# A change to a kernel

A Trainium2 kernel in Tile for eight cores. Each change is traced through the code before it is run; then its result is given, and at the end why.

## The inputs

From the reference program:

~~~python
kernel_name = 'mk_adj_preln_d2_adj_512_a20f2c'
~~~

The reference program's inputs, by name, type and shape, before any split over the cores:

~~~text
x: bfloat16 [4096, 512]
adj: bfloat16 [4096, 4096]
L0_gnn_W_Q: bfloat16 [512, 512]
L0_gnn_W_K: bfloat16 [512, 512]
L0_gnn_W_V: bfloat16 [512, 512]
L1_gnn_kernels: bfloat16 [8, 512, 64]
L1_gnn_attn_self: bfloat16 [8, 64]
L1_gnn_attn_neigh: bfloat16 [8, 64]
L1_gnn_biases: bfloat16 [8, 64]
~~~

## The kernel

This version passes the check below.

~~~python
import math
import concourse.bass as bass
import concourse.tile as tile
from concourse import mybir
from concourse.masks import make_identity
F32 = mybir.dt.float32
BF = mybir.dt.bfloat16
I16 = mybir.dt.int16
AF = mybir.ActivationFunctionType
OP = mybir.AluOpType
AX = mybir.AxisListType
PSUM = bass.MemoryType.PSUM
N, D, H, F = 4096, 512, 8, 64
R = 512
NT = 4
MT = 32
W65 = F + 1
FE = H * W65
PW = FE + 128
GROUPS = [list(range(8))]
LN_EPS = 1e-5
EPS = float(2.0**-52)
C_ERF = 4.0 / math.sqrt(math.pi)
def input_shard_spec():
    return {"x": (("core_a", "core_b", "hbm"), None), "adj": (("core_a", "core_b", "hbm"), None)}
def kernel(tc, ins, outs):
    nc = tc.nc
    x, adj = ins["x"], ins["adj"]
    wq, wk, wv = ins["L0_gnn_W_Q"], ins["L0_gnn_W_K"], ins["L0_gnn_W_V"]
    kern, a_self, a_neigh, bias = (
        ins["L1_gnn_kernels"], ins["L1_gnn_attn_self"], ins["L1_gnn_attn_neigh"], ins["L1_gnn_biases"],
    )
    out = outs[0]
    GATHER = "R p f -> S p R f"
    ENG = {mybir.EngineType.PE, mybir.EngineType.Activation, mybir.EngineType.DVE}
    PB = 8 * PW * 2
    HB = 24 * 1024
    EB = HB + 32 * 1024
    NB = EB + 16 * 1024
    GB = NB + 32 * 1024
    MB = GB + 4096
    BANK = 2048
    EH = 4
    with (
        tc.tile_pool(name="keep", bufs=1) as keep,
        tc.tile_pool(name="keep_a", bufs=1) as keep_a,
        tc.tile_pool(name="wk0", bufs=2) as wk0,
        tc.tile_pool(name="ps", bufs=1, space=PSUM) as ps,
    ):
        order = tc.manual_schedule(engines=ENG)
        order.__enter__()
        xl = [keep.tile([128, D], BF, name=f"xl{t}") for t in range(NT)]
        for t in range(NT):
            (nc.sync, nc.scalar)[t % 2].dma_start(out=xl[t][:], in_=x[t * 128:(t + 1) * 128, :])
        identb = keep.tile([128, 128], BF, name="identb")
        identf = keep.tile([128, 128], F32, name="identf")
        eps_t = keep.tile([128, 2], F32, name="eps_t")
        mhalf = keep.tile([128, 2], F32, name="mhalf")
        nc.vector.memset(eps_t[:], LN_EPS)
        nc.vector.memset(mhalf[:], -0.5)
        zeros = keep_a.tile([128, 512], BF, name="zeros", offset=MB + 8192)
        nc.vector.memset(zeros[:], 0.0)
        make_identity(nc, identf[:])
        nc.vector.tensor_copy(identb[:], identf[:])
        wq_s = keep_a.tile([128, 4, D], BF, name="wq_s", offset=0)
        wk_s = keep_a.tile([128, 4, D], BF, name="wk_s", offset=4096)
        wkT = keep_a.tile([128, 4, D], BF, name="wkT", offset=8192)
        hqT = keep_a.tile([128, 4, R], BF, name="hqT", offset=12288)
        hTl = keep_a.tile([128, 4, 4, 128], BF, name="hTl", offset=16384)
        hl = keep_a.tile([128, 4, D], BF, name="hl", offset=20480)
        hTp = [keep_a.tile([128, 8, 4, 128], BF, name=f"hTp{c}", offset=HB + c * 8192) for c in range(NT)]
        hnp = [keep_a.tile([128, 8, D], BF, name=f"hnp{c}", offset=NB + c * 8192) for c in range(NT)]
        gT = keep_a.tile([128, 4, R], BF, name="gT", offset=GB)
        x2 = keep.tile([128, NT, D], F32, name="x2")
        pays = [keep.tile([128, PW], BF, name=f"pay{t}") for t in range(NT)]
        biasb = keep.tile([128, H * F], BF, name="biasb")
        idx = keep.tile([128, 1], F32, name="idx")
        idn = keep.tile([128, 1], F32, name="idn")
        hidx = keep.tile([128, H], F32, name="hidx")
        selS = keep.tile([128, H], F32, name="selS")
        selN = keep.tile([128, H], F32, name="selN")
        cS = keep.tile([128, 1], F32, name="cS")
        cN = keep.tile([128, 1], F32, name="cN")
        split = keep.tile([96, R], BF, name="split")
        kcat = keep.tile([128, 4, H, F], BF, name="kcat")
        w96 = keep.tile([128, 4, 96], F32, name="w96")
        wv_s = keep.tile([128, 4, D], BF, name="wv_s")
        def ln_scalars(srcs):
            n = len(srcs)
            st = wk0.tile([128, n, 6], F32, name="st")
            mv = wk0.tile([128, n, 2], F32, name="mv")
            rs = wk0.tile([128, n], F32, name="rs")
            ve = wk0.tile([128, n], F32, name="ve")
            nm = wk0.tile([128, n], F32, name="nm")
            for i, src in enumerate(srcs):
                nc.vector.bn_stats(st[:, i, :], src)
                nc.vector.bn_aggr(mv[:, i, :], st[:, i, :])
            nc.gpsimd.tensor_tensor(ve[:], mv[:, :, 1], eps_t[:, 0:n], op=OP.add)
            nc.gpsimd.tensor_tensor(rs[:], ve[:], mhalf[:, 0:n], op=OP.pow)
            if n == 1:
                nc.gpsimd.tensor_scalar(nm[:], mv[:, :, 0], rs[:, 0:1], -1.0, op0=OP.mult, op1=OP.mult)
            else:
                nc.vector.scalar_tensor_tensor(nm[:], mv[:, :, 0], -1.0, rs[:], op0=OP.mult, op1=OP.mult)
            return [(rs[:, i:i + 1], nm[:, i:i + 1]) for i in range(n)]
        def weave(order, **gens):
            for ch in order.replace(" ", ""):
                if ch == "c":
                    with tc.high_priority():
                        next(gens[ch], None)
                else:
                    next(gens[ch], None)
        def pt_tile():
            return ps.tile([128, 8, 128], BF, name="pt", bufs=2, offset=0)
        nc.sync.dma_start(out=wk_s[:], in_=wk[:, :].rearrange("(k p) d -> p k d", p=128))
        nc.sync.dma_start(out=wq_s[:], in_=wq[:, :].rearrange("(k p) d -> p k d", p=128))
        def load_adj(t):
            adjs.append(wk0.tile([128, N], BF, name="adjt", bufs=2))
            nc.sync.dma_start(out=adjs[t][:], in_=adj[t * 128:(t + 1) * 128, :])
        att = keep_a.tile([128, 2, H * F], BF, name="att", offset=MB)
        adjs = [wk0.tile([128, N], BF, name="adjt", bufs=2)]
        nc.sync.dma_start(out=adjs[0][:], in_=adj[0:128, :])
        def wk_tr(d):
            pt = pt_tile()
            for i in range(4):
                nc.tensor.transpose(pt[:, i, :], wk_s[:, i, d * 128:(d + 1) * 128], identb[:])
            nc.scalar.copy(wkT[:, d, :], pt[:, 0:4, :].rearrange("p a b -> p (a b)"))
        for k in range(4):
            nc.sync.dma_start(
                out=kcat[:, k, :, :], in_=kern[:, k * 128:(k + 1) * 128, :].rearrange("h p f -> p h f"))
        for i, a in enumerate((a_self, a_neigh)):
            nc.sync.dma_start(
                out=att[:, i, :], in_=a[:, :].flatten().unsqueeze(0).to_broadcast([128, H * F]))
        def warm(n):
            pw = ps.tile([128, 512], F32, name="warm", offset=7 * BANK)
            for _ in range(n):
                nc.tensor.matmul(pw[:], zeros[:, 0:128], zeros[:], start=True, stop=True)
        warm(13)
        lns = ln_scalars([xl[0][:], xl[1][:]]) + ln_scalars([xl[2][:], xl[3][:]])
        for t in range(NT):
            rs, nm = lns[t]
            nc.scalar.activation(hl[:, t, :], xl[t][:], AF.Relu, bias=nm, scale=rs)
        for t in range(NT):
            pt = pt_tile()
            for k in range(4):
                nc.tensor.transpose(pt[:, k, :], hl[:, t, k * 128:(k + 1) * 128], identb[:])
            nc.vector.tensor_copy(hTl[:, t, :, :], pt[:, 0:4, :])
            warm(2)
            if t == 1:
                wk_tr(0)
        wk_tr(1)
        wk_tr(2)
        wk_tr(3)
        with tc.collective(
            replica_groups=GROUPS, shared_outs=[a[:] for a in (*hTp, *hnp)], sems=8) as cc:
            for c in range(NT):
                cc.remote_dma_broadcast_einops(
                    hTp[c][:].rearrange("p r k n -> p r (k n)"), hTl[:, c, :, :].rearrange("p k n -> p (k n)"),
                    remote_sem=cc.sems[c], repeat=GATHER)
            for c in range(NT):
                cc.remote_dma_broadcast_einops(hnp[c][:], hl[:, c, :], remote_sem=cc.sems[4 + c], repeat=GATHER)
            for c in range(NT):
                cc.wait_inc(cc.sems[c], 16, acquire=[hTp[c][:]])
            for c in range(NT):
                cc.wait_inc(cc.sems[4 + c], 16, acquire=[hnp[c][:]])
        def prep():
            nc.gpsimd.iota(
                idx[:], pattern=[[0, 1]], base=0, channel_multiplier=1, allow_small_or_imprecise_dtypes=True)
            nc.gpsimd.iota(
                hidx[:], pattern=[[1, H]], base=0, channel_multiplier=0, allow_small_or_imprecise_dtypes=True)
            for b in (32, 64):
                nc.vector.tensor_scalar(idx[b:b + 32, :], idx[b:b + 32, :], float(-b), None, op0=OP.add)
            nc.vector.tensor_scalar(idn[:], idx[:], -8.0, None, op0=OP.add)
            nc.vector.tensor_scalar(selS[:], hidx[:], idx[:, 0:1], None, op0=OP.is_equal)
            nc.vector.tensor_scalar(selN[:], hidx[:], idn[:, 0:1], None, op0=OP.is_equal)
            nc.vector.tensor_reduce(cS[:], selS[:], axis=AX.X, op=OP.add)
            nc.vector.tensor_reduce(cN[:], selN[:], axis=AX.X, op=OP.add, negate=True)
            nc.gpsimd.memset(w96[:], 0.0)
            yield
            for k in range(4):
                for i in range(2):
                    pr = keep_a.tile([128, H, F], F32, name="pr", offset=MB + 2048, bufs=2)
                    nc.gpsimd.tensor_tensor(
                        pr[:], kcat[:, k, :, :], att[:, i, :].rearrange("p (h f) -> p h f", f=F), op=OP.mult)
                    nc.vector.tensor_reduce(w96[:, k, i * 8:i * 8 + 8], pr[:], axis=AX.X, op=OP.add)
                nc.gpsimd.tensor_copy(w96[:, k, 32:48], w96[:, k, 0:16])
                nc.gpsimd.tensor_copy(w96[:, k, 64:80], w96[:, k, 0:16])
                yield
            for t in range(NT):
                nc.gpsimd.memset(pays[t][:, 0:FE], 1.0)
                nc.gpsimd.memset(pays[t][:, FE:], 0.0)
        def proj(w, src, dst):
            for d in range(4):
                pu = ps.tile([128, R], F32, name="pu", bufs=2, offset=2 * BANK)
                for k in range(4):
                    nc.tensor.matmul(pu[:], w[:, k, d * 128:(d + 1) * 128], src(k), start=k == 0, stop=k == 3)
                if d % 2 == 0:
                    nc.vector.tensor_copy(dst[:, d, :], pu[:])
                else:
                    last = nc.scalar.copy(dst[:, d, :], pu[:])
            return last
        pg = prep()
        next(pg)
        gate = proj(wq_s, lambda k: hTl[:, :, k, :], hqT)
        with tc.issue_after(gate.ins):
            adjs.append(wk0.tile([128, N], BF, name="adjt", bufs=2))
            nc.scalar.dma_start(out=adjs[1][:], in_=adj[128:256, :])
            nc.scalar.dma_start(out=wv_s[:], in_=wv[:, :].rearrange("(k p) d -> p k d", p=128))
            nc.scalar.dma_start(
                out=biasb[:], in_=bias[:, :].flatten().unsqueeze(0).to_broadcast([128, H * F]))
        proj(wkT, lambda k: hqT[:, k, :], gT)
        maskT = keep_a.tile([128, MT, R], BF, name="maskT", offset=MB)
        def masks(t):
            av = adjs[t][:].rearrange("p (r q) -> p r q", r=8)
            lo, hi = av[:, 0:4, :], av[:, 4:8, :]
            nc.vector.tensor_scalar(lo, lo, 0.0, None, op0=OP.is_gt)
            nc.vector.tensor_scalar(hi, hi, 0.0, 16.0, op0=OP.is_gt, op1=OP.mult)
            yield
            nc.vector.tensor_tensor(lo, lo, hi, op=OP.add)
            yield
            nc.vector.tensor_scalar(av[:, 2:4, :], av[:, 2:4, :], 4.0, None, op0=OP.mult)
            nc.vector.tensor_tensor(av[:, 0:2, :], av[:, 0:2, :], av[:, 2:4, :], op=OP.add)
            nc.vector.tensor_scalar(av[:, 1, :], av[:, 1, :], 2.0, None, op0=OP.mult)
            nc.vector.tensor_tensor(av[:, 0, :], av[:, 0, :], av[:, 1, :], op=OP.add)
            yield
            pt = pt_tile()
            for c in range(4):
                nc.tensor.transpose(pt[:, c, :], av[:, 0, c * 128:(c + 1) * 128], identb[:])
            packed = wk0.tile([128, 4, 128], I16, name="packed", bufs=1)
            nc.vector.tensor_copy(packed[:], pt[:, 0:4, :])
            yield
            mv = maskT[:].bitcast(I16).rearrange("p (c r) n -> p r c n", r=8)
            for r in range(8):
                nc.vector.tensor_scalar(
                    mv[:, r, :, t * 128:(t + 1) * 128], packed[:], 14 - r, 0x4000,
                    op0=OP.logical_shift_left, op1=OP.bitwise_and)
                if r in (3, 7):
                    yield
        scale = 1.0 / math.sqrt(D)
        st_ = {}
        def scores(t):
            sas = []
            mx = wk0.tile([128, 4], F32, name="mx")
            nmx = wk0.tile([128, 1], F32, name="nmx")
            sm = wk0.tile([128, 4], F32, name="sm")
            av = adjs[t][:].rearrange("p (r c n) -> p c r n", r=8, c=NT)
            st_[t] = (sas, nmx, sm, [])
            for c in range(4):
                pss = ps.tile([128, 8, 128], F32, name="pss", bufs=2, offset=4 * BANK)
                for hh in range(2):
                    for k in range(4):
                        nc.tensor.matmul(
                            pss[:, hh * 4:(hh + 1) * 4, :], gT[:, k, t * 128:(t + 1) * 128],
                            hTp[c][:, hh * 4:(hh + 1) * 4, k, :], start=k == 0, stop=k == 3)
                sa = keep_a.tile([128, 8, 128], F32, name="sa", bufs=4, offset=EB)
                sas.append(sa)
                nc.vector.tensor_tensor_reduce(
                    sa[:], pss[:], av[:, c, :, :], scale, -3.0e38, OP.mult, OP.max, mx[:, c:c + 1])
                if c == 3:
                    nc.vector.tensor_reduce(nmx[:], mx[:], axis=AX.X, op=OP.max, negate=True)
                yield
        def exp(t, c):
            sas, nmx, sm, p = st_[t]
            pc = wk0.tile([128, 8, 128], BF, name="p", bufs=4)
            p.append(pc)
            nc.scalar.activation(
                pc[:], sas[c][:], AF.Exp, bias=nmx[:, 0:1], scale=1.0, accum_out=sm[:, c:c + 1])
        def attend(t, nxt):
            p = st_[t][3]
            pu = ps.tile([128, D], F32, name="pU", offset=3 * BANK)
            st_[t] += (pu,)
            pTs = []
            def tr(c):
                pt = pt_tile()
                for r in range(8):
                    nc.tensor.transpose(pt[:, r, :], p[c][:, r, :], identb[:])
                pT = wk0.tile([128, 8, 128], BF, name="pT", bufs=3)
                nc.scalar.copy(pT[:], pt[:])
                pTs.append(pT)
            def mm(c):
                for r in range(8):
                    nc.tensor.matmul(
                        pu[:], pTs[c][:, r, :], hnp[c][:, r, :], start=c + r == 0, stop=c == 3 and r == 7)
            for c in range(5):
                if c < 4:
                    tr(c)
                    yield
                    if nxt is not None and c > 0:
                        exp(nxt, c - 1)
                if c > 0:
                    mm(c - 1)
                    yield
            if nxt is not None:
                exp(nxt, 3)
        def chain(t):
            sm, pu = st_[t][2], st_[t][4]
            rsm = wk0.tile([128, 1], F32, name="rsm")
            nc.vector.tensor_reduce(rsm[:], sm[:], axis=AX.X, op=OP.add)
            nc.vector.reciprocal(rsm[:], rsm[:])
            u = keep_a.tile([128, D], BF, name="u", offset=20736)
            nc.vector.tensor_scalar(u[:], pu[:], rsm[:, 0:1], None, op0=OP.mult)
            yield
            pt = pt_tile()
            for k in range(4):
                nc.tensor.transpose(pt[:, k, :], u[:, k * 128:(k + 1) * 128], identb[:])
            uT = keep_a.tile([128, 4, 128], BF, name="uT", offset=21760)
            nc.scalar.copy(uT[:], pt[:, 0:4, :])
            yield
            po = ps.tile([128, D], F32, name="po", offset=2 * BANK)
            for k in range(4):
                nc.tensor.matmul(po[:], uT[:, k, :], wv_s[:, k, :], start=k == 0, stop=k == 3)
            nc.vector.tensor_tensor(x2[:, t, :], po[:], xl[t][:], op=OP.add)
            ((rs, nm),) = ln_scalars([x2[:, t, :]])
            yield
            h2 = wk0.tile([128, D], F32, name="h2", bufs=1)
            nc.scalar.activation(h2[:], x2[:, t, :], AF.Relu, bias=nm, scale=rs)
            yield
            ptf = ps.tile([128, 4, 128], F32, name="ptf", offset=2 * BANK)
            for k in range(4):
                nc.tensor.transpose(ptf[:, k, :], h2[:, k * 128:(k + 1) * 128], identf[:])
            h2Tf = wk0.tile([128, 4, 128], F32, name="h2Tf", bufs=1)
            h2Tb = keep_a.tile([128, 4, 128], BF, name="h2Tb", offset=22784)
            nc.vector.tensor_copy(h2Tf[:], ptf[:])
            nc.scalar.copy(h2Tb[:], h2Tf[:])
            yield
            pa = ps.tile([96, 128], F32, name="pt", bufs=2, offset=0)
            for k in range(4):
                nc.tensor.matmul(pa[:], w96[:, k, :], h2Tf[:, k, :], start=k == 0, stop=k == 3)
            pf = ps.tile([128, D], F32, name="pf", offset=2 * BANK)
            for k in range(4):
                nc.tensor.matmul(
                    pf[:], h2Tb[:, k, :], kcat[:, k, :, :].rearrange("p h f -> p (h f)"),
                    start=k == 0, stop=k == 3)
            nc.scalar.copy(
                pays[t][:, 0:FE].rearrange("p (h w) -> p h w", w=W65)[:, :, 0:F],
                pf[:].rearrange("p (h f) -> p h f", f=F))
            sl = slice(t * 128, (t + 1) * 128)
            sp = split[:, sl]
            r1 = wk0.tile([96, 128], F32, name="r1", bufs=1)
            mid = wk0.tile([96, 128], BF, name="mid", bufs=1)
            nc.vector.tensor_copy(sp, pa[:])
            nc.vector.tensor_tensor(r1[:], pa[:], sp, op=OP.subtract)
            nc.vector.tensor_copy(mid[:], r1[:])
            nc.vector.tensor_copy(split[32:64, sl], mid[32:64, :])
            nc.vector.tensor_tensor(split[64:96, sl], r1[64:96, :], mid[64:96, :], op=OP.subtract)
            nc.vector.tensor_scalar(
                pays[t][0:96, FE:], sp, cN[0:96, 0:1], cS[0:96, 0:1], op0=OP.mult, op1=OP.add)
            yield
        pieces = [((0, 1), 0, 4), ((2, 3), 0, 4), ((4, 5), 0, 4), ((6,), 0, 4), ((7,), 0, 3), ((7,), 3, 1)]
        full = [(g, min(3, MT - g), 0, NT) for g in range(0, MT, 3)]
        late = [(0, 12, 3, 1), (12, 12, 3, 1), (24, 3, 0, NT), (27, 3, 0, NT), (30, 2, 0, NT)]
        first = [(g, 4, 0, 2) for g in range(0, 16, 4)]
        second = [(0, 8, 2, 1), (8, 8, 2, 1)] + [(g, 2, 0, 3) for g in range(16, 24, 2)]
        early = [
            [(h, *g) for h in (0, 1) for g in first] + [(h, *g) for h in range(2, EH) for g in first],
            [(h, *g) for h in range(2, EH) for g in second] + [(h, *g) for h in (0, 1) for g in second],
        ]
        accs, rsels = {}, {}
        stage, pend, fresh, nz = [], [], set(), [0]
        def rsel_for(h, lo, hi):
            if h not in rsels:
                rsels[h] = keep_a.tile([96, R], BF, name="rsel", bufs=4, offset=EB + 12288)
            nc.vector.tensor_scalar(
                rsels[h][:, lo:hi], split[:, lo:hi], selS[0:96, h:h + 1], selN[0:96, h:h + 1],
                op0=OP.mult, op1=OP.add)
        def group_z(h, j0, n, t0, nt, one_bank, first, last):
            w = nt * 128
            e = keep_a.tile([128, 3 * R], BF, name="e", bufs=3, offset=HB + 2 * PB)
            ev = e[:, 0:n * w].rearrange("p (n w) -> p n w", w=w)
            if one_bank:
                sub = 512 // w
                for i in range(0, n, sub):
                    k = min(sub, n - i)
                    z = ps.tile([128, 512], F32, name="ze", bufs=3, offset=4 * BANK)
                    for q in range(k):
                        j = j0 + i + q
                        nc.tensor.matmul(
                            z[:, q * w:(q + 1) * w], payall[j // 8][0:96, j % 8, FE:],
                            rsels[h][:, t0 * 128:t0 * 128 + w], start=True, stop=True)
                    nc.scalar.activation(
                        e[:, i * w:(i + k) * w], z[:, 0:k * w], AF.Derivative_Erf)
            else:
                z = ps.tile([128, 3 * 512], F32, name=f"z{nz[0] % 2}", offset=(4 * BANK, 0)[nz[0] % 2])
                nz[0] += 1
                zv = z[:, 0:n * w].rearrange("p (n w) -> p n w", w=w)
                zs = [z[:, i * w:(i + 1) * w] for i in range(n)]
                for i in range(n):
                    j = j0 + i
                    nc.tensor.matmul(
                        zs[i], payall[j // 8][0:96, j % 8, FE:], rsels[h][:, t0 * 128:t0 * 128 + w],
                        start=True, stop=True)
                nc.scalar.activation(ev, zv, AF.Derivative_Erf)
            stage.append((h, j0, n, t0, nt, ev, first, last))
        def group_mask():
            h, j0, n, t0, nt, ev, first, last = stage.pop(0)
            w = nt * 128
            m = keep_a.tile([128, 3 * R], BF, name="m", bufs=4, offset=EB)
            mv = m[:, 0:n * w].rearrange("p (n w) -> p n w", w=w)
            nc.vector.tensor_tensor(mv, ev, maskT[:, j0:j0 + n, t0 * 128:t0 * 128 + w], op=OP.mult)
            pend.append((h, j0, n, t0, nt, mv, first, last))
        def acc_of(h, t):
            if h < 2:
                bank, n, slot = (7, 6, h * 3 + t) if t < 3 else (3, 2, h)
            elif h < EH and not part:
                bank, n, slot = 3, 6, (h - 2) * 3 + t
            else:
                bank, n, slot = (3, 7)[h % 2], NT, t
            if bank not in accs:
                accs[bank] = ps.tile([128, n, W65], F32, name=f"acc{bank}", offset=bank * BANK)
                fresh.add(bank)
            return bank, accs[bank], slot
        def group_main():
            h, j0, n, t0, nt, mv, first, last = pend.pop(0)
            for i in range(n):
                j = j0 + i
                for q in range(nt):
                    bank, acc, slot = acc_of(h, t0 + q)
                    nc.tensor.matmul(
                        acc[:, slot, :], mv[:, i, q * 128:(q + 1) * 128],
                        payall[j // 8][:, j % 8, h * W65:(h + 1) * W65],
                        start=bank in fresh, stop=last and i == n - 1, skip_group_check=True)
                    fresh.discard(bank)
            return h if last else None
        def flush(keep_n):
            while len(stage) > min(1, keep_n):
                group_mask()
            while len(pend) > max(keep_n - 1, 0):
                done = group_main()
                if done is not None:
                    fin.append(finish(done))
            for f in list(fin):
                if next(f, 1) or keep_n == 0:
                    for _ in f:
                        pass
                    fin.remove(f)
        def finish(h):
            if h < 2:
                segs = [(accs[7][:, h * 3:h * 3 + 3, :], 0, 3), (accs[3][:, h:h + 1, :], 3, 1)]
                if h == 1:
                    accs.clear()
            else:
                acc = accs[(3, 7)[h % 2]]
                segs = [(acc[:], 0, NT)]
            if h < H - 1:
                if h != 1:
                    yield 0
                accs.pop((3, 7)[h % 2], None) if h > 1 else None
            if 2 <= h < EH:
                total = keep_a.tile([128, NT, W65], F32, name="total", offset=22784)
                nc.vector.tensor_tensor(
                    total[:, 0:3, :], acc[:, 0:3, :], part[0][:, (h - 2) * 3:(h - 1) * 3, :], op=OP.add)
                nc.vector.tensor_copy(total[:, 3, :], acc[:, 3, :])
                segs = [(total[:], 0, NT)]
                yield 0
            den = wk0.tile([128, NT], F32, name="den")
            y = keep_a.tile([128, NT, F], F32, name="y", bufs=2, offset=20736)
            hs = slice(h * F, (h + 1) * F)
            for i, (heads, p0, pn) in enumerate(pieces):
                if h not in heads:
                    continue
                dst = mine[i][:, :, heads.index(h), :]
                ps_, pe = p0, p0 + pn
                if h == H - 1:
                    segs = [(acc[:, ps_:pe, :], ps_, pn)]
                for a, t, n in segs:
                    nc.vector.tensor_scalar(den[:, t:t + n], a[:, :, F], EPS * C_ERF, None, op0=OP.add)
                nc.vector.reciprocal(den[:, ps_:pe], den[:, ps_:pe])
                if h not in (1, H - 1):
                    yield 0
                if pn == 1:
                    nc.vector.scalar_tensor_tensor(
                        y[:, ps_, :], acc[:, ps_, 0:F], den[:, ps_:pe], biasb[:, hs], op0=OP.mult, op1=OP.add)
                else:
                    for a, t, n in segs:
                        nc.vector.tensor_tensor(
                            y[:, t:t + n, :], a[:, :, 0:F], den[:, t:t + n].unsqueeze(2).to_broadcast([128, n, F]),
                            op=OP.mult)
                    if h != H - 1:
                        yield 0
                    nc.vector.tensor_tensor(
                        y[:, ps_:pe, :], y[:, ps_:pe, :], biasb[:, hs].unsqueeze(1).to_broadcast([128, pn, F]),
                        op=OP.add)
                    if h != H - 1:
                        yield 0
                nc.vector.scalar_tensor_tensor(
                    dst, y[:, ps_:pe, :], 0.0, x2[:, ps_:pe, hs], op0=OP.max, op1=OP.add)
                if h == heads[-1]:
                    ship(i)
                while h == H - 1 and not closing:
                    yield 0
        s0, s1, s2, s3 = (scores(t) for t in range(4))
        m0, m1, m2, m3 = (masks(t) for t in range(4))
        a0, a1, a2, a3 = attend(0, 1), attend(1, 2), attend(2, 3), attend(3, None)
        c0, c1, c2, c3 = (chain(t) for t in range(4))
        weave("sspspsp", s=s0, p=pg)
        for c in range(4):
            exp(0, c)
        weave("sspmsmp", s=s1, m=m0, p=pg)
        weave("ttstmttm", t=a0, s=s1, m=m0)
        load_adj(2)
        weave("tmtmnttn", t=a0, m=m0, n=m1)
        order.__exit__(None, None, None)
        weave("cscscsttcs", s=s2, c=c0, t=a1)
        weave("tnctnt", t=a1, c=c0, n=m1)
        load_adj(3)
        weave("tncttntt", t=a1, c=c0, n=m1)
        weave("cscscsttcs", s=s3, c=c1, t=a2)
        payall = [
            keep_a.tile([128, 8, PW], BF, name=f"payall{t}", offset=(0, PB, HB, HB + PB)[t]) for t in range(NT)]
        with tc.collective(
            replica_groups=GROUPS, shared_outs=[a[:] for a in payall], sems=4) as cc:
            def send(t):
                cc.remote_dma_broadcast_einops(payall[t][:], pays[t][:], remote_sem=cc.sems[t], repeat=GATHER)
            def recv(t):
                cc.wait_inc(cc.sems[t], 16, acquire=[payall[t][:]])
            send(0)
            weave("tcmtmtcmtmtmtmtt", t=a2, c=c1, m=m2)
            dummy = wk0.tile([128, 1], F32, name="dummy")
            nc.scalar.activation(dummy[:], st_[3][2][:, 0:1], AF.Derivative_Erf)
            send(1)
            recv(0)
            recv(1)
            fin, part, closing = [], [], []
            def early_groups():
                for lo, hi, groups in ((0, 256, early[0]), (256, 384, early[1])):
                    for h in range(EH):
                        rsel_for(h, lo, hi)
                    for g in groups:
                        group_z(*g, True, False, False)
                        flush(3)
                        if groups is early[1] and g[0] < 2 and not part and all(q[0] < 2 for q in stage + pend):
                            sums = keep.tile([128, 6, W65], F32, name="sums")
                            nc.vector.tensor_copy(sums[:], accs.pop(3)[:])
                            part.append(sums)
                        yield
            eg = early_groups()
            weave("cttneectneectnteeecteneeectteeeecee", t=a3, c=c2, n=m3, e=eg)
            send(2)
            recv(2)
            weave("cncnenceeeceeceec", c=c3, n=m3, e=eg)
            for _ in eg:
                pass
            for g in (s0, s1, s2, s3, c0, c1, c2, c3, a0, a1, a2, a3, m0, m1, m2, m3, pg):
                assert not list(g)
            order = tc.manual_schedule(engines=ENG)
            order.__enter__()
            send(3)
            recv(3)
        every = [
            keep_a.tile([128, 8, pn * len(g) * F], BF, name=f"every{i}", offset=NB + 4096 * g[0] + 1024 * p0)
            for i, (g, p0, pn) in enumerate(pieces)]
        mine = [
            keep_a.tile([128, pn, len(g), F], BF, name=f"mine{i}", offset=GB + 512 * g[0] + 128 * p0)
            for i, (g, p0, pn) in enumerate(pieces)]
        with tc.collective(
            replica_groups=GROUPS, shared_outs=[a[:] for a in every], sems=len(pieces)) as cc:
            def ship(i):
                cc.remote_dma_broadcast_einops(
                    every[i][:], mine[i][:].rearrange("p t h f -> p (t h f)"), remote_sem=cc.sems[i], repeat=GATHER)
            for h in range(EH):
                rsel_for(h, 384, 512)
            work = [(0, g) for g in late[0:2]] + [(1, g) for g in late[0:2]]
            work += [(0, g) for g in late[2:]] + [(1, g) for g in late[2:]]
            work += [(h, g) for h in range(2, EH) for g in late]
            work += [(h, g) for h in range(EH, H - 1) for g in full]
            last = [(g, min(6, MT - g), 0, 2) for g in range(0, MT, 6)]
            last += [(0, 12, 2, 1), (12, 12, 2, 1), (24, 8, 2, 1)]
            tail = [(0, 12, 3, 1), (12, 12, 3, 1), (24, 4, 3, 1), (28, 4, 3, 1)]
            for h, g in work + [(H - 1, g) for g in last]:
                if g[0] == 24 and EH - 2 < h < H - 1:
                    rsel_for(h + 1, 0, R)
                group_z(h, *g, False, False, g[0] + g[1] == MT and (h < H - 1 or g[2] == 2))
                flush(3)
            for g in tail:
                group_z(H - 1, *g, False, False, False)
                flush(3)
            closing.append(1)
            flush(0)
            for i, (g, p0, pn) in enumerate(pieces):
                cc.wait_inc(cc.sems[i], 16, acquire=[every[i][:]])
                cols = out[:, g[0] * F:(g[-1] + 1) * F].rearrange("(r t p) d -> p r t d", r=8, p=128)
                src = every[i][:].rearrange("p r (t d) -> p r t d", t=pn)
                if pn == NT:
                    nc.sync.dma_start(
                        out=cols.rearrange("p r t d -> p (r t) d"), in_=src.rearrange("p r t d -> p (r t) d"))
                else:
                    for q in range(pn):
                        nc.sync.dma_start(out=cols[:, :, p0 + q, :], in_=src[:, :, q, :])
        order.__exit__(None, None, None)
~~~

## The check

Each version is built for the chip and then run in the instruction-level simulator with its race detector on. The run must end, and the outputs must be finite and agree with the reference within bounds. A version can fail by a data race, a semaphore race, a deadlock, NaN or inf, wrong values, a read of memory that it has not written, or a refusal by the build. The simulator fills memory that was never written with NaN and refuses most reads of bytes that still belong to an earlier tile. Tile gives a tile its slot at its first write; tiles of one tag take their slots in the order in which the code first writes them, while other ready work may be reordered; a deadlock over slots is found when the kernel is built.

## Change 1, to the kernel above

~~~diff
--- before.py
+++ after.py
@@ -145,11 +145,6 @@
                 nc.tensor.transpose(pt[:, k, :], hl[:, t, k * 128:(k + 1) * 128], identb[:])
             nc.vector.tensor_copy(hTl[:, t, :, :], pt[:, 0:4, :])
             warm(2)
-            if t == 1:
-                wk_tr(0)
-        wk_tr(1)
-        wk_tr(2)
-        wk_tr(3)
         with tc.collective(
             replica_groups=GROUPS, shared_outs=[a[:] for a in (*hTp, *hnp)], sems=8) as cc:
             for c in range(NT):
@@ -188,7 +183,7 @@
             for t in range(NT):
                 nc.gpsimd.memset(pays[t][:, 0:FE], 1.0)
                 nc.gpsimd.memset(pays[t][:, FE:], 0.0)
-        def proj(w, src, dst):
+        def proj(w, src, dst, between=None):
             for d in range(4):
                 pu = ps.tile([128, R], F32, name="pu", bufs=2, offset=2 * BANK)
                 for k in range(4):
@@ -197,10 +192,12 @@
                     nc.vector.tensor_copy(dst[:, d, :], pu[:])
                 else:
                     last = nc.scalar.copy(dst[:, d, :], pu[:])
+                if between is not None:
+                    between(d)
             return last
         pg = prep()
         next(pg)
-        gate = proj(wq_s, lambda k: hTl[:, :, k, :], hqT)
+        gate = proj(wq_s, lambda k: hTl[:, :, k, :], hqT, wk_tr)
         with tc.issue_after(gate.ins):
             adjs.append(wk0.tile([128, N], BF, name="adjt", bufs=2))
             nc.scalar.dma_start(out=adjs[1][:], in_=adj[128:256, :])
@@ -345,7 +342,7 @@
             nc.vector.tensor_scalar(
                 pays[t][0:96, FE:], sp, cN[0:96, 0:1], cS[0:96, 0:1], op0=OP.mult, op1=OP.add)
             yield
-        pieces = [((0, 1), 0, 4), ((2, 3), 0, 4), ((4, 5), 0, 4), ((6,), 0, 4), ((7,), 0, 3), ((7,), 3, 1)]
+        pieces = [((0, 1), 0, 4), ((2, 3), 0, 4), ((4, 5), 0, 4), ((6, 7), 0, 3), ((6, 7), 3, 1)]
         full = [(g, min(3, MT - g), 0, NT) for g in range(0, MT, 3)]
         late = [(0, 12, 3, 1), (12, 12, 3, 1), (24, 3, 0, NT), (27, 3, 0, NT), (30, 2, 0, NT)]
         first = [(g, 4, 0, 2) for g in range(0, 16, 4)]
@@ -362,7 +359,7 @@
             nc.vector.tensor_scalar(
                 rsels[h][:, lo:hi], split[:, lo:hi], selS[0:96, h:h + 1], selN[0:96, h:h + 1],
                 op0=OP.mult, op1=OP.add)
-        def group_z(h, j0, n, t0, nt, one_bank, first, last):
+        def group_z(h, j0, n, t0, nt, one_bank, last):
             w = nt * 128
             e = keep_a.tile([128, 3 * R], BF, name="e", bufs=3, offset=HB + 2 * PB)
             ev = e[:, 0:n * w].rearrange("p (n w) -> p n w", w=w)
@@ -389,14 +386,14 @@
                         zs[i], payall[j // 8][0:96, j % 8, FE:], rsels[h][:, t0 * 128:t0 * 128 + w],
                         start=True, stop=True)
                 nc.scalar.activation(ev, zv, AF.Derivative_Erf)
-            stage.append((h, j0, n, t0, nt, ev, first, last))
+            stage.append((h, j0, n, t0, nt, ev, last))
         def group_mask():
-            h, j0, n, t0, nt, ev, first, last = stage.pop(0)
+            h, j0, n, t0, nt, ev, last = stage.pop(0)
             w = nt * 128
             m = keep_a.tile([128, 3 * R], BF, name="m", bufs=4, offset=EB)
             mv = m[:, 0:n * w].rearrange("p (n w) -> p n w", w=w)
             nc.vector.tensor_tensor(mv, ev, maskT[:, j0:j0 + n, t0 * 128:t0 * 128 + w], op=OP.mult)
-            pend.append((h, j0, n, t0, nt, mv, first, last))
+            pend.append((h, j0, n, t0, nt, mv, last))
         def acc_of(h, t):
             if h < 2:
                 bank, n, slot = (7, 6, h * 3 + t) if t < 3 else (3, 2, h)
@@ -409,7 +406,7 @@
                 fresh.add(bank)
             return bank, accs[bank], slot
         def group_main():
-            h, j0, n, t0, nt, mv, first, last = pend.pop(0)
+            h, j0, n, t0, nt, mv, last = pend.pop(0)
             for i in range(n):
                 j = j0 + i
                 for q in range(nt):
@@ -417,33 +414,38 @@
                     nc.tensor.matmul(
                         acc[:, slot, :], mv[:, i, q * 128:(q + 1) * 128],
                         payall[j // 8][:, j % 8, h * W65:(h + 1) * W65],
-                        start=bank in fresh, stop=last and i == n - 1, skip_group_check=True)
+                        start=bank in fresh, stop=last is not None and i == n - 1, skip_group_check=True)
                     fresh.discard(bank)
-            return h if last else None
+            return None if last is None else (h, last)
         def flush(keep_n):
             while len(stage) > min(1, keep_n):
                 group_mask()
             while len(pend) > max(keep_n - 1, 0):
                 done = group_main()
                 if done is not None:
-                    fin.append(finish(done))
+                    fin.append(finish(*done))
             for f in list(fin):
                 if next(f, 1) or keep_n == 0:
                     for _ in f:
                         pass
                     fin.remove(f)
-        def finish(h):
+        def finish(h, i):
+            heads, p0, pn = pieces[i]
+            pe = p0 + pn
+            hs = slice(h * F, (h + 1) * F)
             if h < 2:
                 segs = [(accs[7][:, h * 3:h * 3 + 3, :], 0, 3), (accs[3][:, h:h + 1, :], 3, 1)]
                 if h == 1:
                     accs.clear()
             else:
-                acc = accs[(3, 7)[h % 2]]
-                segs = [(acc[:], 0, NT)]
-            if h < H - 1:
-                if h != 1:
-                    yield 0
-                accs.pop((3, 7)[h % 2], None) if h > 1 else None
+                bank = (3, 7)[h % 2]
+                acc = accs[bank]
+                if pe == NT:
+                    accs.pop(bank)
+                segs = [(acc[:, p0:pe, :], p0, pn)]
+            rush = h == 1 or pn == 1
+            if not rush:
+                yield 0
             if 2 <= h < EH:
                 total = keep_a.tile([128, NT, W65], F32, name="total", offset=22784)
                 nc.vector.tensor_tensor(
@@ -453,40 +455,28 @@
                 yield 0
             den = wk0.tile([128, NT], F32, name="den")
             y = keep_a.tile([128, NT, F], F32, name="y", bufs=2, offset=20736)
-            hs = slice(h * F, (h + 1) * F)
-            for i, (heads, p0, pn) in enumerate(pieces):
-                if h not in heads:
-                    continue
-                dst = mine[i][:, :, heads.index(h), :]
-                ps_, pe = p0, p0 + pn
-                if h == H - 1:
-                    segs = [(acc[:, ps_:pe, :], ps_, pn)]
+            dst = mine[i][:, :, heads.index(h), :]
+            for a, t, n in segs:
+                nc.vector.tensor_scalar(den[:, t:t + n], a[:, :, F], EPS * C_ERF, None, op0=OP.add)
+            nc.vector.reciprocal(den[:, p0:pe], den[:, p0:pe])
+            if not rush:
+                yield 0
+            if pn == 1:
+                nc.vector.scalar_tensor_tensor(
+                    y[:, p0, :], acc[:, p0, 0:F], den[:, p0:pe], biasb[:, hs], op0=OP.mult, op1=OP.add)
+            else:
                 for a, t, n in segs:
-                    nc.vector.tensor_scalar(den[:, t:t + n], a[:, :, F], EPS * C_ERF, None, op0=OP.add)
-                nc.vector.reciprocal(den[:, ps_:pe], den[:, ps_:pe])
-                if h not in (1, H - 1):
-                    yield 0
-                if pn == 1:
-                    nc.vector.scalar_tensor_tensor(
-                        y[:, ps_, :], acc[:, ps_, 0:F], den[:, ps_:pe], biasb[:, hs], op0=OP.mult, op1=OP.add)
-                else:
-                    for a, t, n in segs:
-                        nc.vector.tensor_tensor(
-                            y[:, t:t + n, :], a[:, :, 0:F], den[:, t:t + n].unsqueeze(2).to_broadcast([128, n, F]),
-                            op=OP.mult)
-                    if h != H - 1:
-                        yield 0
                     nc.vector.tensor_tensor(
-                        y[:, ps_:pe, :], y[:, ps_:pe, :], biasb[:, hs].unsqueeze(1).to_broadcast([128, pn, F]),
-                        op=OP.add)
-                    if h != H - 1:
-                        yield 0
-                nc.vector.scalar_tensor_tensor(
-                    dst, y[:, ps_:pe, :], 0.0, x2[:, ps_:pe, hs], op0=OP.max, op1=OP.add)
-                if h == heads[-1]:
-                    ship(i)
-                while h == H - 1 and not closing:
-                    yield 0
+                        y[:, t:t + n, :], a[:, :, 0:F], den[:, t:t + n].unsqueeze(2).to_broadcast([128, n, F]),
+                        op=OP.mult)
+                yield 0
+                nc.vector.tensor_tensor(
+                    y[:, p0:pe, :], y[:, p0:pe, :], biasb[:, hs].unsqueeze(1).to_broadcast([128, pn, F]), op=OP.add)
+                yield 0
+            nc.vector.scalar_tensor_tensor(
+                dst, y[:, p0:pe, :], 0.0, x2[:, p0:pe, hs], op0=OP.max, op1=OP.add)
+            if h == heads[-1]:
+                ship(i)
         s0, s1, s2, s3 = (scores(t) for t in range(4))
         m0, m1, m2, m3 = (masks(t) for t in range(4))
         a0, a1, a2, a3 = attend(0, 1), attend(1, 2), attend(2, 3), attend(3, None)
@@ -519,13 +509,13 @@
             send(1)
             recv(0)
             recv(1)
-            fin, part, closing = [], [], []
+            fin, part = [], []
             def early_groups():
                 for lo, hi, groups in ((0, 256, early[0]), (256, 384, early[1])):
                     for h in range(EH):
                         rsel_for(h, lo, hi)
                     for g in groups:
-                        group_z(*g, True, False, False)
+                        group_z(*g, True, None)
                         flush(3)
                         if groups is early[1] and g[0] < 2 and not part and all(q[0] < 2 for q in stage + pend):
                             sums = keep.tile([128, 6, W65], F32, name="sums")
@@ -561,19 +551,22 @@
             work = [(0, g) for g in late[0:2]] + [(1, g) for g in late[0:2]]
             work += [(0, g) for g in late[2:]] + [(1, g) for g in late[2:]]
             work += [(h, g) for h in range(2, EH) for g in late]
-            work += [(h, g) for h in range(EH, H - 1) for g in full]
-            last = [(g, min(6, MT - g), 0, 2) for g in range(0, MT, 6)]
-            last += [(0, 12, 2, 1), (12, 12, 2, 1), (24, 8, 2, 1)]
-            tail = [(0, 12, 3, 1), (12, 12, 3, 1), (24, 4, 3, 1), (28, 4, 3, 1)]
-            for h, g in work + [(H - 1, g) for g in last]:
-                if g[0] == 24 and EH - 2 < h < H - 1:
+            work += [(h, g) for h in range(EH, H - 2) for g in full]
+            for h in (H - 2, H - 1):
+                work += [(h, (g, min(6, MT - g), 0, 2)) for g in range(0, MT, 6)]
+                work += [(h, (g, n, 2, 1)) for g, n in ((0, 12), (12, 12), (24, 8))]
+            work += [(H - 2, (g, n, 3, 1)) for g, n in ((0, 12), (12, 12), (24, 8))]
+            work += [(H - 1, (g, n, 3, 1)) for g, n in ((0, 12), (12, 12), (24, 4), (28, 4))]
+            for q, (h, g) in enumerate(work):
+                if g[0] == 24 and EH - 2 < h < H - 1 and h + 1 not in rsels:
                     rsel_for(h + 1, 0, R)
-                group_z(h, *g, False, False, g[0] + g[1] == MT and (h < H - 1 or g[2] == 2))
+                last = None
+                if g[0] + g[1] == MT:
+                    last = next((
+                        i for i, (heads, p0, pn) in enumerate(pieces)
+                        if h in heads and p0 + pn == g[2] + g[3]), None)
+                group_z(h, *g, False, last)
                 flush(3)
-            for g in tail:
-                group_z(H - 1, *g, False, False, False)
-                flush(3)
-            closing.append(1)
             flush(0)
             for i, (g, p0, pn) in enumerate(pieces):
                 cc.wait_inc(cc.sems[i], 16, acquire=[every[i][:]])
~~~

### Trace

1. Hunks in the diff's order.
 - The four `wk_tr` calls leave the LayerNorm/transpose block. They touch tag `pt` (banks 0 and 1) and `wkT`.
 - `proj` gains `between`; the first call passes `wk_tr`. It touches `pu` (banks 2 and 3), `pt` and `wkT`.
 - `pieces` goes from six entries to five; heads 6 and 7 now share `((6, 7), 0, 3)` and `((6, 7), 3, 1)`. `every`, `mine`, and the collective's `sems=len(pieces)` are sized from it.
 - `group_z`, `group_mask` and `group_main` drop `first`, and `last` becomes a piece index or None.
 - `finish(h, i)` handles one piece, with new yield rules (`rush`) and new popping of `accs`.
 - `closing` disappears.
 - The work list splits head 6 as head 7 was split, and puts both heads' column 3 at the end.

2. Moved `wk_tr`. Does `wkT` get all its rows before a read? `proj(wq_s, ..., wk_tr)` calls `between(d)` for d = 0..3, so `wkT[:, 0..3, :]` is complete in the code before `proj(wkT, ...)`. `wk_s` (4096..8191), `hTl` (16384..20479) and `wkT` (8192..12287) are disjoint. One `pt` is 8·128·2 = 2048 bytes, so two buffers fill banks 0 and 1, clear of `pu`. Each `pt` is drained by an ACT copy before its buffer returns. `gate` is still the `hqT` copy for d = 3. Closed.

3. `last` computation. For heads 0 to 5 the ending group is `(30, 2, 0, NT)`; 0 + 4 = 4 equals p0 + pn of the pair's piece, so i = 0, 1 or 2. For head 6, `(30, 2, 0, 2)` gives 2, which matches nothing, hence None. `(24, 8, 2, 1)` gives 3, so i = 3. `(24, 8, 3, 1)` gives 4, so i = 4. Head 7's `(28, 4, 3, 1)` gives i = 4. The early groups pass None. The positions in `group_z(h, *g, False, last)` match the new signature. Consistent.

4. Accumulator banks. Head 6 uses bank 3 and head 7 bank 7. `finish(5, 2)` pops bank 7 at its first `next`; head 6's nine early groups come before head 7's first, so its reads of `acc` are in the code before a new `acc7` is written. Head 6's `finish(6, 3)` has pe = 3 and does not pop, so bank 3 keeps slot 3 for the final groups. Fresh bits: `start` is used once per bank, and slot 3 uses other columns that the first matmul's clear left unwritten, so its first write overwrites, as the Trainium skill's PSUM page describes. Sound.

5. `rsels`. The four buffers go to heads 0 to 3, then 4 to 7 in turn. Head 7's is written at head 6's group starting at 24, when head 3's last use is past. The later groups `(6, (24, 8, ...))` skip because of `h + 1 not in rsels`. Heads 6 and 7 are then both live in different buffers. Closed.

6. `every` addresses. The offset is `NB + 4096 * g[0] + 1024 * p0`, and the shape `[128, 8, pn * len(g) * F]` in bf16.
 - i = 0, 1, 2: 8·4·2·64·2 = 8192 bytes at NB + 0, 8192, 16384.
 - i = 3: 8·3·2·64·2 = 6144 bytes at NB + 24576, ending at NB + 30720.
 - i = 4: 8·1·2·64·2 = 2048 bytes at NB + 24576 + 3072 = NB + 27648, ending at NB + 29696.
 Piece 4 lies wholly inside piece 3. Before, head 7's pieces had one head: 3072 bytes at NB + 28672, then 1024 at NB + 31744, exactly adjacent. The stride of 1024 per column belongs to one head; two heads need 2048.

7. `mine` addresses. The offset is `GB + 512 * g[0] + 128 * p0`. i = 3: 3·2·64·2 = 768 bytes at GB + 3072, ending at GB + 3840. i = 4: 256 bytes at GB + 3072 + 384 = GB + 3456, ending at GB + 3712. These overlap too.

8. Question: does reuse by release make the `mine` overlap harmless? That needs every access to `mine3` to come before `mine4`'s first write. Number head 7's group `(24, 8, 2, 1)` as L. Under `flush(3)` a group is computed at its own flush, masked one flush later, and its matmuls are issued three flushes later.
 - L: `finish(7, 3)` starts in flush L+3. With pn = 3 it yields four times: L+3, L+4, L+5, L+6. Its write to `mine[3]` and `ship(3)` fall in flush L+7.
 - Head 6's column 3 groups are L+1 to L+3; the last has its matmuls in flush L+6. `finish(6, 4)` has `rush` true and pn == 1, so it meets no yield and runs to the end in flush L+6, writing `mine[4][:, :, 0, :]`.
 Thus `mine4` is first written one flush before head 7's half of `mine3` is written and sent.

9. Consequence on the engines. The second `order = tc.manual_schedule(engines=ENG)` covers DVE, so code order is taken there. `mine4`'s first write on DVE must wait for the slot that `mine3` holds. `mine3` is released only after its later DVE write and the `ship(3)` send. That DVE write stands behind the waiting one in the same queue. This is a cycle on one engine, with no way out by reordering.

10. The `every` overlap gives a second cycle. Both are in `shared_outs=[a[:] for a in every]`, so both must be held as receive targets over the same collective. `every3` is released only after `cc.wait_inc(cc.sems[3], 16, acquire=[every[3][:]])` and the output DMA reads inside it. How the builder acquires them is not printed. If it did not hold them apart, a peer's piece 4 could land over piece 3 before the output read.

11. Remaining places. `y` has two buffers: `finish(7, 3)` writes one in flush L+5 and `finish(6, 4)` the other in L+6; `finish(6, 3)` ended earlier. `den` in `wk0` has two as well. `sems=5` matches five ships and five waits. `cols` for the pieces of heads 6 and 7 takes columns 384..511, and `src` gives d = 128 per t, in step with "t h f". No fault there.

12. Weighing. The overlaps in steps 6 and 7 are certain from the arithmetic. The order in step 8 is fixed by the generators. Slot tracking turns them into waits that close a circle, found when the kernel is built, before any wrong byte can be read. A race, a foreign-tile read or a plain refusal of overlapping shared outputs would need the builder to treat the overlap otherwise. The forecast is a deadlock over slots.

Verdict before the run: it deadlocks (chance of passing: 3 in 100).

### Result

The version deadlocked.

~~~text
concourse.bass_interp.DeadlockException: Deadlock detected!
Tile every4_1999 (needed by I-2005, InstRemoteDMABroadcastHostgenTriggerAnt from kernel.py::544) is waiting for a slot of tag 'offset=101376 bytes=2048 bufs=1 align_bytes=32' of pool 'keep_a' (bufs=1); live tiles on the bytes of that tag's free slots: every3_1998.
Tile mine4_2004 (needed by I-3531, InstTensorScalarPtr from kernel.py::476) is waiting for a slot of tag 'offset=109952 bytes=256 bufs=1 align_bytes=32' of pool 'keep_a' (bufs=1); live tiles on the bytes of that tag's free slots: mine3_2003.
If tiles on the same bytes must be live at the same time, give one of them other bytes, for example with offset= or a larger ring window.
Core 0, ins I-2356, InstRemoteDMABroadcastHostgenTriggerAnt from kernel.py::547 deadlocked waiting for instruction I-2005, InstRemoteDMABroadcastHostgenTriggerAnt from kernel.py::544 to complete in instruction I-2356
Core 0, ins I-2650, InstRemoteDMABroadcastHostgenTriggerAnt from kernel.py::547 deadlocked waiting for instruction I-2005, InstRemoteDMABroadcastHostgenTriggerAnt from kernel.py::544 to complete in instruction I-2650
Core 0, ins I-2650, InstRemoteDMABroadcastHostgenTriggerAnt from kernel.py::547 deadlocked waiting for instruction I-2356, InstRemoteDMABroadcastHostgenTriggerAnt from kernel.py::547 to start in instruction I-2650
Core 0, ins I-3106, InstRemoteDMABroadcastHostgenTriggerAnt from kernel.py::547 deadlocked waiting for instruction I-2650, InstRemoteDMABroadcastHostgenTriggerAnt from kernel.py::547 to start in instruction I-3106
Core 0, ins I-3540, InstTensorTensor from kernel.py::395 deadlocked waiting for instruction I-3531, InstTensorScalarPtr from kernel.py::476 to start in instruction I-3540
Core 0, ins I-3553, InstTensorScalarPtr from kernel.py::476 deadlocked waiting for instruction I-3540, InstTensorTensor from kernel.py::395 to start in instruction I-3553
[cut]
~~~

## Trying a fix

Steps 6 and 7 found both overlaps: every4_1999 at 101376 is NB + 27648, inside every3_1998; mine4_2004 at 109952 is GB + 3456, inside mine3_2003. The column stride must scale with `len(g)` in both offsets. The message is cut.

~~~diff
--- before.py
+++ after.py
@@ -537,8 +537,9 @@
             recv(3)
         every = [
-            keep_a.tile([128, 8, pn * len(g) * F], BF, name=f"every{i}", offset=NB + 4096 * g[0] + 1024 * p0)
+            keep_a.tile(
+                [128, 8, pn * len(g) * F], BF, name=f"every{i}", offset=NB + 4096 * g[0] + 1024 * p0 * len(g))
             for i, (g, p0, pn) in enumerate(pieces)]
         mine = [
-            keep_a.tile([128, pn, len(g), F], BF, name=f"mine{i}", offset=GB + 512 * g[0] + 128 * p0)
+            keep_a.tile([128, pn, len(g), F], BF, name=f"mine{i}", offset=GB + 512 * g[0] + 128 * p0 * len(g))
             for i, (g, p0, pn) in enumerate(pieces)]
         with tc.collective(
~~~

`every4` moves to NB + 30720, where `every3` ends, and ends at NB + 32768, which is GB. `mine4` moves to GB + 3840, where `mine3` ends, and ends at GB + 4096, which is MB. Both waits vanish and no new bytes are used. The remaining risk is a fault hidden in the split of head 6, in `acc3` or in the `y` slots; their order in the code holds, so a pass is likely. Chance of passing: 91 in 100.

The patched version passed the check.

The pass confirms that, with the two offsets apart, both waits are gone and the split of head 6, `acc3` and `y` meet the check; the patched version was not run on a chip. The patch cures the fault, adds no order and keeps the whole change. The forecast's "no new bytes are used" holds against the kernel before the change; against the failing version, `every4` and `mine4` reach new bytes. Neither of the two offset edits was tested alone.

## Why change 1 failed

The deciding rule is the message's: tiles that must be live at the same time need other bytes. All of `every` is live together through `shared_outs`, and `mine3` and `mine4` are in use together because the flush order interleaves heads 6 and 7. Before the change, every piece with `p0` above 0 had one head, so a column stride without `len(g)` was right.

On a chip. The build stops while the instructions are being ordered, so no program exists and nothing reaches a chip.

The trace in hindsight. Steps 6 and 7 decided the case, and both hold. Step 8's flush count, L+6 for `finish(6, 4)` and L+7 for `finish(7, 3)`, also holds, and with step 9 it gives the circle on DVE. Step 10 left open how the builder holds `shared_outs`; the message settles that one remote DMA instruction needs `every4` while `every3` is live. The race that the step suggests if the tiles were not held apart was not run.

To carry over. When a change puts more heads into a column piece, recompute the start and end of every tile whose `offset=` has a per-column stride. Then check that tiles live together, such as all `shared_outs` of one collective, do not overlap.
